# A change to a kernel

A Trainium2 kernel in raw Bass. Each change is traced through the code before it is run; then its result is given, and at the end why.

## The inputs

From the reference program:

~~~python
kernel_name = 'mk_xattn_ffn_d2_seqx_r4_5eabf1'
~~~

The reference program's inputs, by name, type and shape:

~~~text
x: float32 [16, 256, 256]
ctx_1024: float32 [16, 256, 256]
mask_1x1xSxS2_if1: int32 [1, 1, 256, 256]
L0_xattn_Wq: float32 [256, 256]
L0_xattn_bq: float32 [256]
L0_xattn_Wk: float32 [256, 256]
L0_xattn_bk: float32 [256]
L0_xattn_Wv: float32 [256, 256]
L0_xattn_bv: float32 [256]
L0_xattn_Wo: float32 [256, 256]
L0_xattn_bo: float32 [256]
L0_ffn_router_w: float32 [256, 16]
L0_ffn_router_b: float32 [16]
L0_ffn_gate_up_proj: float32 [16, 256, 512]
L0_ffn_gate_up_bias: float32 [16, 512]
L0_ffn_down_proj: float32 [16, 256, 256]
L0_ffn_down_bias: float32 [16, 256]
L1_xattn_Wq: float32 [256, 256]
L1_xattn_bq: float32 [256]
L1_xattn_Wk: float32 [256, 256]
L1_xattn_bk: float32 [256]
L1_xattn_Wv: float32 [256, 256]
L1_xattn_bv: float32 [256]
L1_xattn_Wo: float32 [256, 256]
L1_xattn_bo: float32 [256]
L1_ffn_w_gate: int32 [768, 256]
L1_ffn_w_up: int32 [768, 256]
L1_ffn_w_down: int32 [256, 768]
~~~

## The kernel

This version passes the check below. Parts that the changes do not touch are left out, as marked.

~~~python
from contextlib import ExitStack
import numpy as np
import concourse.bass as bass
from concourse import mybir
ALU = mybir.AluOpType
ACT = mybir.ActivationFunctionType
F32 = mybir.dt.float32
F32R = mybir.dt.float32r
F16 = mybir.dt.float16
BF16 = mybir.dt.bfloat16
I32 = mybir.dt.int32
U32 = mybir.dt.uint32
AX_X = mybir.AxisListType.X
P = 128
D = 256
KC = D // P
TOKENS = 4096
H = 16
E = 16
DH = D // H
UNIT = 256
UNITS = TOKENS // UNIT
QT = UNIT // P
EPS = 1e-5
MSTEP = 32768.0
# ... lines 26 to 31 stand in the diff
        @block.gpsimd
# ... lines 33 to 43 stand in the diff
        ps_s = ctx.enter_context(nc.psum_tensor(f"{tag}_ps_s", [P, 2, QT, UNIT], F32))
        ps_t = ctx.enter_context(nc.psum_tensor(f"{tag}_ps_t", [P, 2, QT, UNIT], F32))
        ps_o = ctx.enter_context(nc.psum_tensor(f"{tag}_ps_o", [P, 2, 2, UNIT], F32))
        ps_a = ctx.enter_context(nc.psum_tensor(f"{tag}_ps_a", [P, 2, UNIT], F32))
        ps_b = ctx.enter_context(nc.psum_tensor(f"{tag}_ps_b", [P, 2, UNIT], F32))
        w_raw = sb("w_raw", [P, 4, D])
        wq = sb("wq", [P, 2, KC, D], F32R)
        wk = sb("wk", [P, 2, KC, D], F32R)
        wv = sb("wv", [P, 2, KC, D], F32R)
        wo = sb("wo", [P, 2, 4, D], F32R)
        bq = sb("bq", [P, 2])
        bk = sb("bk", [P, 2])
        bv = sb("bv", [P, D])
# ... lines 57 to 64 stand in the diff
        cin = sb("cin", [P, 2, KC, UNIT])
        chi = sb("chi", [P, 2, KC, UNIT], F32R)
        clo = sb("clo", [P, 2, KC, UNIT], F32R)
        qs = sb("qs", [P, 2, 8, UNIT], F16)
        ks = sb("ks", [P, 2, 8, UNIT], F16)
        v1 = sb("v1", [P, 2, QT, H, 32])
        stats = sb("stats", [P, QT, 6])
        mv = sb("mv", [P, QT, 2])
        rstd = sb("rstd", [P, QT])
        xn = sb("xn", [P, QT, D])
        xhi = sb("xhi", [P, KC, UNIT], F32R)
        xlo = sb("xlo", [P, KC, UNIT], F32R)
# ... lines 77 to 85 stand in the diff
        yout = sb("yout", [P, 2, QT, D])
        w_loaded = sem("w_loaded")
# ... lines 88 to 93 stand in the diff
            @block.sync
            def _(sp):
                sp.dma_start(bq[:], w["bq"]).then_inc(const_loaded, 16)
# ... lines 97 to 104 stand in the diff
                    sp.dma_start(w_raw[:, 0:4 if name == "wo" else 2, :], w[name]).then_inc(w_loaded, 16)
            @block.gpsimd
            def _(pool):
                nc.gpsimd.memset(ident[:], 0.0).then_inc(gp, 1)
                nc.gpsimd.memset(ident16[:], 0.0).then_inc(gp, 1)
                nc.gpsimd.memset(v1[:], 1.0).then_inc(gp, 1)
                nc.gpsimd.memset(half[:], -0.5).then_inc(gp, 1)
                pool.wait_ge(gp, 4)
                for m in (ident, ident16):
                    nc.gpsimd.affine_select(out=m[:], in_=m[:], compare_op=ALU.not_equal, fill=1.0, base=0,
                                            pattern=[[-1, P]], channel_multiplier=1).then_inc(gp, 1)
# ... lines 116 to 122 stand in the diff
                    dve.wait_ge(w_loaded, 16 * (n + 1))
                    if name == "wq":
                        nc.vector.tensor_scalar(w_raw[:, 0:c], w_raw[:, 0:c], DH ** -0.5, None, ALU.mult).then_inc(const_ready, 1)
                        done += 1
                        dve.wait_ge(const_ready, done)
                    nc.vector.tensor_copy(dst[:, 0], w_raw[:, 0:c]).then_inc(const_ready, 1)
# ... lines 129 to 137 stand in the diff
        xn_done = sem("xn_done"); xt_done = sem("xt_done"); xhi_done = sem("xhi_done"); xlo_done = sem("xlo_done")
        chi_done = sem("chi_done"); clo_done = sem("clo_done"); xbo_done = sem("xbo_done")
        q_done = sem("q_done"); k_done = sem("k_done"); v_done = sem("v_done")
        qh_done = sem("qh_done"); ql_done = sem("ql_done"); kh_done = sem("kh_done"); kl_done = sem("kl_done")
        v1_done = sem("v1_done"); qs_stacked = sem("qs_stacked"); ks_stacked = sem("ks_stacked")
        s_done = sem("s_done"); max_done = sem("max_done"); mtr_done = sem("mtr_done"); mh_done = sem("mh_done")
# ... lines 144 to 156 stand in the diff
            step(-2, 0, False, False, True)
            step(-1, 1, False, True, True)
            with eng.Fori(0, UNITS // 2 - 1) as r:
# ... lines 160 to 163 left out
        def start(eng, sems):
            for s in sems:
                eng.sem_inc(s, CREDIT)
        with nc.Block() as block:
            @block.sync
            def _(sp):
                def load(u, b):
                    sp.wait_ge(xn_done, c1 + 2 * (u - 1))
                    sp.wait_ge(xbo_done, c1 + u - 1)
                    for q, view in enumerate(x_in(u)):
                        sp.dma_start(xin[:, b, q], view).then_inc(x_loaded[b], 16)
                    sp.wait_ge(clo_done, c1 + u - 1)
                    sp.sem_inc(apart, 1)
                    sp.dma_start(cin[:, b], ctx_t(u)).then_inc(ctx_loaded[b], 16)
                def step(u, b, t, s, p):
                    if not s and not t:
                        load(0, 0)
                        load(1, 1)
                    if s:
# ... lines 183 to 189 stand in the diff
                            sp.wait_ge(st_done, c1 + 16 * u + 16)
                            sp.sem_inc(apart, 1)
                        for dst, stacked, hi, lo, hi_done, lo_done, order in (
                                (qs, qs_stacked, 0, 1, qh_done, ql_done, (0, 2, 1)),
                                (ks, ks_stacked, 2, 3, kh_done, kl_done, (0, 1, 2))):
                            parts = (hi, lo, hi) if dst is qs else (hi, hi, lo)
                            sp.wait_ge(hi_done, c1 + u + 3)
                            for n in order:
                                if parts[n] == lo:
                                    sp.wait_ge(lo_done, c1 + u + 3)
                                for par in range(2):
                                    row = 64 * par + 16 * n
# ... lines 202 to 221 left out
                for b in range(2):
                    sp.wait_ge(stored[b], 16 + 32 * (UNITS // 2))
            @block.gpsimd
# ... lines 225 to 231 stand in the diff
                    pool.wait_ge(xn_done, c1 + 2 * n)
                    pool.sem_inc(apart, 1)
# ... lines 234 to 239 stand in the diff
                    nc.gpsimd.tensor_copy(chi[:, b], cin[:, b]).then_inc(chi_done, 1)
                    pool.wait_ge(chi_done, c1 + n + 1)
                    nc.gpsimd.tensor_tensor(clo[:, b], cin[:, b], chi[:, b].bitcast(F32), ALU.subtract).then_inc(clo_done, 1)
                    pool.wait_ge(x_loaded[b], (n - b) * 16 + 32)
                    pool.wait_ge(y_done, c1 + n - 1)
# ... lines 245 to 250 stand in the diff
                start(act, counters["act"])
# ... lines 252 to 370 stand in the diff
                                                           bv[:].rearrange("p (h d) -> p h d", d=DH), ALU.add)
                        last.then_inc(v1_done, 1)
                    if t:
                        dve.wait_ge(wo_done, c1 + u + 1)
                        dve.wait_ge(xbo_done, c1 + u + 1)
# ... lines 376 to 380 left out
                        nc.vector.tensor_tensor(yout[:, b], ps_b[:], xbo[:, b], ALU.add).then_inc(y_done, 1)
                run_units(dve, step)
            @block.tensor
            def _(pe):
                start(pe, counters["pe"])
                def three(out, pairs):
                    ops = [(x, y) for ah, al, bh, bl in pairs for x, y in ((ah, bh), (ah, bl), (al, bh))]
                    for i, (x, y) in enumerate(ops):
                        last = nc.tensor.matmul(out, x, y, start=i == 0, stop=i == len(ops) - 1)
# ... lines 390 to 459 stand in the diff
                        last.then_inc(v_done, 1)
# ... lines 461 to 472 stand in the diff
def routed_experts(nc, x_in, x_out, w):
    T = TOKENS // P
    C = 4
    CH = T // C
    K = 4
    R = SLOT_ROWS
# ... lines 479 to 482 left out
    with ExitStack() as ctx:
        def sb(name, shape, dt=F32):
            return ctx.enter_context(nc.sbuf_tensor(f"ex_{name}", shape, dt))
        def sem(name):
            return ctx.enter_context(nc.semaphore(f"ex_{name}"))
# ... lines 488 to 495 left out
        ident = sb("ident", [P, P]); ident16 = sb("ident16", [P, P], F16)
        apart = sem("apart")
        with ExitStack() as rctx:
            def rt(name, shape, dt=F32):
                return rctx.enter_context(nc.sbuf_tensor(f"rt_{name}", shape, dt))
            def rsem(name):
                return rctx.enter_context(nc.semaphore(f"rt_{name}"))
# ... lines 503 to 505 left out
            ps_t = rctx.enter_context(nc.psum_tensor("rt_ps_t", [P, 512], F32))
# ... lines 507 to 512 left out
            xin = rt("xin", [P, 2, C, D]); xn = rt("xn", [P, 2, C, D]); xh = rt("xh", [P, 2, C, 2, D], F16)
# ... lines 514 to 520 left out
            stats_done = rsem("stats_done"); mv_done = rsem("mv_done"); var_done = rsem("var_done"); rstd_done = rsem("rstd_done")
            xn_done = rsem("xn_done"); hi_done = rsem("hi_done"); lo_done = rsem("lo_done")
            xt_done = rsem("xt_done"); xt_copied = rsem("xt_copied"); lg_done = rsem("lg_done"); lg_added = rsem("lg_added")
# ... lines 524 to 530 left out
            with nc.Block() as block:
# ... lines 532 to 652 left out
                def _(pe):
# ... lines 654 to 667 left out
                    for s in (xt_done, lg_done):
                        pe.sem_inc(s, CREDIT)
                    chunks(pe, step)
            ex = rt("ex", [P, T, K]); total = rt("total", [P, T])
# ... lines 672 to 678 stand in the diff
            step_done = rsem("step_done"); ex_done = rsem("ex_done"); took_done = rsem("took_done"); rank_done = rsem("rank_done")
            lanes_done = rsem("lanes_done"); groups_done = rsem("groups_done"); added = rsem("added"); inverted = rsem("inverted")
            with nc.Block() as block:
                @block.vector
                def _(dve):
                    n = 0
                    def then(ins):
                        nonlocal n
                        n += 1
                        ins.then_inc(step_done, 1)
                        dve.wait_ge(step_done, n)
                    nc.vector.tensor_tensor(ex[:], best[:, :, 0:K], best[:, :, 0:1].to_broadcast([P, T, K]), ALU.subtract).then_inc(ex_done, 1)
# ... lines 691 to 707 left out
                    then(nc.vector.reduce_sum(tiles[:], over[:], axis=AX_X))
                    then(nc.vector.tensor_tensor_scan(end[:], one_e[:], tiles[:], 0.0, ALU.mult, ALU.add))
                    then(nc.vector.tensor_tensor(first[:], end[:], tiles[:], ALU.subtract))
                    then(nc.vector.tensor_scalar(first[:], first[:], float(R), None, ALU.mult))
                    then(nc.vector.tensor_tensor(rank[:], upto[:].rearrange("p e t -> p t e"), sums[:], ALU.subtract))
                    then(nc.vector.tensor_tensor(rank[:], rank[:], ps_r[:, 1].rearrange("p (t e) -> p t e", e=E), ALU.add))
                    then(nc.vector.tensor_tensor(rank[:], rank[:], first[:].unsqueeze(1).to_broadcast([P, T, E]), ALU.add))
# ... lines 715 to 728 stand in the diff
                            dve.wait_ge(added, t - 3)
                        nc.vector.tensor_tensor(at_lane[:, s], lanef[:, t].unsqueeze(2).to_broadcast([P, K, P]),
                                                row_iota[:].unsqueeze(1).to_broadcast([P, K, P]), ALU.is_equal).then_inc(lanes_done, 1)
                        for k in range(K):
                            nc.vector.tensor_scalar(at_group[:, s, k], half_iota[:], groupf[:, t, k:k + 1], token_id[:, t:t + 1],
                                                    ALU.is_equal, ALU.mult).then_inc(groups_done, 1)
                    then(nc.vector.tensor_tensor(past[:], end[0:1].unsqueeze(1).to_broadcast([1, TILES, E]),
# ... lines 736 to 759 left out
        with ExitStack() as cctx:
            def cb(name, shape, dt=F32):
                return cctx.enter_context(nc.sbuf_tensor(f"cp_{name}", shape, dt))
            def csem(name):
                return cctx.enter_context(nc.semaphore(f"cp_{name}"))
# ... lines 765 to 768 left out
            rows = cb("rows", [P, 2, 2, 2 * D], F16)
# ... lines 770 to 776 left out
            y_done = csem("y_done"); y_copied = csem("y_copied")
# ... lines 778 to 790 left out
            def at(i, each=1):
# ... lines 792 to 903 left out
        with ExitStack() as mctx:
            def mb(name, shape, dt=F32):
                return mctx.enter_context(nc.sbuf_tensor(f"cb_{name}", shape, dt))
            def msem(name):
                return mctx.enter_context(nc.semaphore(f"cb_{name}"))
            ps_s = mctx.enter_context(nc.psum_tensor("cb_ps_s", [P, 2, 512], F32))
# ... lines 910 to 998 left out
def gated_ffn(nc, x_in, x_out, w):
    U = 512
    UN = TOKENS // U
    QT = U // P
    HC = 768 // P
    S = float(np.float32(1.0 / 127.0))
    with ExitStack() as ctx:
        def sb(name, shape, dt=F32):
            return ctx.enter_context(nc.sbuf_tensor(f"ff_{name}", shape, dt))
        def sem(name):
            return ctx.enter_context(nc.semaphore(f"ff_{name}"))
# ... lines 1010 to 1017 left out
        ident = sb("ident", [P, P]); half = sb("half", [P, QT])
        xin = sb("xin", [P, 2, QT, D])
        xres = sb("xres", [P, 2, QT, D])
        stats = sb("stats", [P, QT, 6]); mv = sb("mv", [P, QT, 2]); rstd = sb("rstd", [P, QT])
        xn = sb("xn", [P, QT, D])
        xhi = sb("xhi", [P, KC, U], F32R); xlo = sb("xlo", [P, KC, U], F32R)
# ... lines 1024 to 1061 left out
        c1 = CREDIT
        x_loaded = [sem("x_loaded0"), sem("x_loaded1")]
        res_loaded = [sem("res_loaded0"), sem("res_loaded1")]
        stats_done = sem("stats_done"); mv_done = sem("mv_done"); rs1 = sem("rs1"); rstd_done = sem("rstd_done")
        xn_done = sem("xn_done"); xt_done = sem("xt_done"); xhi_done = sem("xhi_done"); xlo_done = sem("xlo_done")
# ... lines 1067 to 1086 left out
        with nc.Block() as block:
# ... lines 1088 to 1200 left out
            def _(pe):
                start(pe, counters["pe"])
                def step(u, b, n, g, d):
                    for j in range(HC):
# ... lines 1205 to 1214 left out
                        if d and j < 4:
# ... lines 1216 to 1218 left out
                            toks = slice(j * P, j * P + P)
# ... lines 1220 to 1232 left out
def build(nc, ins, out, only=None):
    x = ins["x"]
    scratch = lambda name: nc.dram_tensor(name, [TOKENS, D], F32, kind="Internal").ap()
    x1 = out if only == "L0" else scratch("x1")
    x2 = out if only == "MOE" else scratch("x2")
    x3 = out if only == "L1" else scratch("x3")
    def natural(a):
        return lambda u: [a[bass.ds(u * UNIT + q * P, P), :] for q in range(2)]
    def wide(a):
        return lambda u: a[bass.ds(u * 512, 512), :].rearrange("(q p) d -> p q d", p=P)
    def by_position(a):
        v = a.rearrange("(b n) d -> n b d", b=16)
        return lambda u: [v[bass.ds(u * 16 + 8 * q, 8)] for q in range(2)]
    def weights(layer):
        w = {n: ins[f"{layer}_{n}"] for n in ("wq", "wk", "wv", "wo", "bq", "bk", "bv", "bo")}
        for n in ("wq", "wk", "wv", "wo"):
            w[n] = w[n].rearrange("(c p) n -> p c n", p=P)
        return w
    def tiles(a):
        return a.rearrange("(q p) k -> p q k", p=P)
# ... lines 1253 to 1263 stand in the diff
def layout(i):
    a = {"x": i["x"].reshape(TOKENS, D)}
    ctx = i["ctx_1024"]
    a["ctxT0"] = ctx.transpose(2, 0, 1).reshape(D, TOKENS)
# ... lines 1268 to 1275 stand in the diff
            a[f"{layer}_b{n}"] = i[f"{layer}_xattn_b{n}"][_ORDER].reshape(2, P).T
        a[f"{layer}_wv"] = i[f"{layer}_xattn_Wv"].T
        wo = np.zeros((H, 2, DH, D), np.float32)
        wo[:, 0] = i[f"{layer}_xattn_Wo"].T.reshape(H, DH, D)
        a[f"{layer}_wo"] = wo.reshape(2 * D, D)
# ... lines 1281 to 1293 left out
def kernel(**inputs):
# ... lines 1295 to 1298 left out
    ins = {k[3:]: nc.dram_tensor(k, v.shape, mybir.dt.from_np(v.dtype), kind="ExternalInput").ap() for k, v in arrays.items()}
# ... lines 1300 to 1303 left out
~~~

## The check

Each version is built for the chip and then run in the instruction-level simulator with its race detector on. The run must end, and the outputs must be finite and agree with the reference within bounds. A version can fail by a data race, a semaphore race, a deadlock, NaN or inf, wrong values, a read of memory that it has not written, or a refusal by the build. The simulator fills memory that was never written with NaN and refuses most reads of bytes that still belong to an earlier tile.

## Change 1, to the kernel above

~~~diff
--- before.py
+++ after.py
@@ -26,6 +26,7 @@
 MASKED = 65280.0 * MSTEP
 SLOT_ROWS = 256
 TILES = 80
+LAG = 3
 CREDIT = 16
 def clear(nc, sems):
     with nc.Block() as block:
@@ -33,11 +34,14 @@
         def _(pool):
             for s in sems:
                 pool.sem_clear(s)
-def attention(nc, tag, x_in, x_out, ctx_t, w, mask_q, mask_k):
+def attention(nc, tag, x_in, x_out, ctx_t, w, masks, kinds):
     with ExitStack() as ctx:
         def sb(name, shape, dt=F32):
             return ctx.enter_context(nc.sbuf_tensor(f"{tag}_{name}", shape, dt))
         sems = []
+        span = P if kinds else UNIT
+        rows_s = 48 + (8 if kinds else 0)
+        rows_t = rows_s + 2
         def sem(name):
             sems.append(ctx.enter_context(nc.semaphore(f"{tag}_{name}")))
             return sems[-1]
@@ -57,8 +61,9 @@
         bo = sb("bo", [P, D])
         ident = sb("ident", [P, P])
         ident16 = sb("ident16", [P, P], BF16)
-        mraw = sb("mraw", [P, 2, QT, UNIT], I32)
-        mbias = sb("mbias", [P, 2, QT, UNIT], BF16)
+        if masks:
+            mraw = sb("mraw", [P, 2, QT, UNIT], I32)
+            mbias = sb("mbias", [P, 2, QT, UNIT], BF16)
         half = sb("half", [P, QT])
         xin = sb("xin", [P, 2, QT, D])
         xbo = sb("xbo", [P, 2, QT, D])
@@ -77,9 +82,9 @@
         nat = sb("nat", [P, 4, 2, UNIT], F16)
         mx = sb("mx", [P, QT, H])
         mt = sb("mt", [H, 2, UNIT], F16)
-        pt = sb("pt", [P, 4, QT, UNIT])
-        rec = sb("rec", [P, 2, UNIT])
-        recs = sb("recs", [P, 2, UNIT])
+        pt = sb("pt", [P, 8, QT, span])
+        rec = sb("rec", [P, UNIT])
+        recs = sb("recs", [P, UNIT])
         an = sb("an", [P, 2, UNIT])
         ahi = sb("ahi", [P, 4, UNIT], F32R)
         alo = sb("alo", [P, 4, UNIT], F32R)
@@ -88,6 +93,8 @@
         w_used = sem("w_used")
         const_loaded = sem("const_loaded")
         const_ready = sem("const_ready")
+        ks_set = sem("ks_set")
+        kinds_loaded = sem("kinds_loaded")
         gp = sem("gp_setup")
         apart = sem("apart")
         with nc.Block() as block:
@@ -97,8 +104,14 @@
                 sp.dma_start(bk[:], w["bk"]).then_inc(const_loaded, 16)
                 sp.dma_start(bv[:], w["bv"].partition_broadcast(P)).then_inc(const_loaded, 16)
                 sp.dma_start(bo[:], w["bo"].partition_broadcast(P)).then_inc(const_loaded, 16)
-                sp.dma_start(mraw[:, 0], mask_q).then_inc(const_loaded, 16)
-                sp.dma_start(mraw[:, 1], mask_k).then_inc(const_loaded, 16)
+                for i in range(2):
+                    if masks:
+                        sp.dma_start(mraw[:, i], masks[i]).then_inc(const_loaded, 16)
+                if kinds:
+                    sp.wait_ge(ks_set, 2)
+                    for par in range(2):
+                        for dst, rows in zip((qs, ks), kinds):
+                            sp.dma_start(dst[64 * par + 48:64 * par + 56].rearrange("p b j t -> p (b j t)"), rows).then_inc(kinds_loaded, 16)
                 for n, name in enumerate(("wq", "wk", "wv", "wo")):
                     if n:
                         sp.wait_ge(w_used, n)
@@ -116,7 +129,7 @@
             @block.vector
             def _(dve):
                 for top in (32, 96):
-                    nc.vector.memset(ks[top:top + 32], -MSTEP)
+                    nc.vector.memset(ks[top:top + 32], -MSTEP).then_inc(ks_set, 1)
                 done = 0
                 for n, (name, dst) in enumerate((("wq", wq), ("wk", wk), ("wv", wv), ("wo", wo))):
                     c = 4 if name == "wo" else 2
@@ -129,9 +142,12 @@
                     done += 1
                     dve.wait_ge(const_ready, done)
                     nc.vector.tensor_tensor(dst[:, 1], w_raw[:, 0:c], dst[:, 0].bitcast(F32), ALU.subtract).then_inc(w_used, 1)
-                dve.wait_ge(const_loaded, 96)
+                dve.wait_ge(const_loaded, 96 if masks else 64)
+                if kinds:
+                    dve.wait_ge(kinds_loaded, 64)
                 nc.vector.tensor_scalar(bq[:], bq[:], DH ** -0.5, None, ALU.mult)
-                nc.vector.tensor_scalar(mbias[:], mraw[:], 0.0, -MASKED, ALU.is_equal, ALU.mult)
+                if masks:
+                    nc.vector.tensor_scalar(mbias[:], mraw[:], 0.0, -MASKED, ALU.is_equal, ALU.mult)
         c1 = CREDIT
         x_loaded = [sem("x_loaded0"), sem("x_loaded1")]; ctx_loaded = [sem("ctx_loaded0"), sem("ctx_loaded1")]
         stats_done = sem("stats_done"); mv_done = sem("mv_done"); rs1 = sem("rs1"); rstd_done = sem("rstd_done")
@@ -144,13 +160,13 @@
         ml_done = sem("ml_done"); m_stacked = sem("m_stacked")
         st_done = sem("st_done"); exp_done = sem("exp_done"); pv_done = sem("pv_done")
         rec_done = sem("rec_done"); recs_done = sem("recs_done"); an_done = sem("an_done")
-        ahi_done = sem("ahi_done"); alo_done = sem("alo_done"); wo_done = sem("wo_done"); y_done = sem("y_done")
+        ahi_done = sem("ahi_done"); alo_done = sem("alo_done"); alo3_done = sem("alo3_done"); wo_done = sem("wo_done"); y_done = sem("y_done")
         stored = [sem("stored0"), sem("stored1")]
         counters = {
             "act": [xhi_done, qh_done, kh_done, mh_done, exp_done, ahi_done],
-            "dve": [stats_done, mv_done, xn_done, xlo_done, ql_done, kl_done, v1_done, max_done, ml_done,
-                    rec_done, recs_done, an_done, alo_done, y_done],
-            "pool": [rs1, rstd_done, chi_done, clo_done, xbo_done],
+            "dve": [stats_done, mv_done, xlo_done, ql_done, kl_done, v1_done, max_done, ml_done,
+                    rec_done, recs_done, an_done, alo3_done, y_done],
+            "pool": [rs1, rstd_done, xn_done, chi_done, clo_done, xbo_done, alo_done],
             "pe": [xt_done, q_done, k_done, v_done, s_done, mtr_done, st_done, pv_done, wo_done],
         }
         def run_units(eng, step):
@@ -183,7 +199,7 @@
                         for i, done in ((0, mh_done), (1, ml_done)):
                             sp.wait_ge(done, c1 + u + 2)
                             for par in range(2):
-                                row = 64 * par + 48 + i
+                                row = 64 * par + rows_s + i
                                 sp.dma_start(qs[row:row + 1, 1 - b], mt[8 * par:8 * par + 8, i, :]).then_inc(m_stacked, 16)
                     if p:
                         if t:
@@ -225,7 +241,12 @@
             def _(pool):
                 start(pool, counters["pool"])
                 def step(u, b, t, s, p):
+                    def part_low(g):
+                        pool.wait_ge(ahi_done, c1 + 4 * u + g + 1)
+                        nc.gpsimd.tensor_tensor(alo[:, g], an[:, g % 2], ahi[:, g].bitcast(F32), ALU.subtract).then_inc(alo_done, 1)
                     if not p:
+                        for g in range(3 if t else 0):
+                            part_low(g)
                         return
                     n = u + 2
                     pool.wait_ge(mv_done, c1 + 2 * n + 2)
@@ -234,6 +255,12 @@
                     nc.gpsimd.tensor_scalar(rstd[:], mv[:, :, 1], EPS, None, ALU.add).then_inc(rs1, 1)
                     pool.wait_ge(rs1, c1 + n + 1)
                     nc.gpsimd.tensor_tensor(rstd[:], rstd[:], half[:], ALU.pow).then_inc(rstd_done, 1)
+                    pool.wait_ge(rstd_done, c1 + n + 1)
+                    pool.wait_ge(xt_done, c1 + n)
+                    pool.sem_inc(apart, 1)
+                    for q in range(QT):
+                        nc.gpsimd.tensor_scalar(xn[:, q], xin[:, b, q], mv[:, q, 0:1], rstd[:, q:q + 1],
+                                                ALU.subtract, ALU.mult).then_inc(xn_done, 1)
                     pool.wait_ge(ctx_loaded[b], (n - b) * 8 + 16)
                     pool.wait_ge(v_done, c1 + n - 1)
                     pool.sem_inc(apart, 1)
@@ -245,6 +272,8 @@
                     for q in range(QT):
                         last = nc.gpsimd.tensor_tensor(xbo[:, b, q], xin[:, b, q], bo[:], ALU.add)
                     last.then_inc(xbo_done, 1)
+                    for g in range(3 if t else 0):
+                        part_low(g)
                 run_units(pool, step)
             @block.scalar
             def _(act):
@@ -252,119 +281,111 @@
                 def step(u, b, t, s, p):
                     def exps(h):
                         act.wait_ge(st_done, c1 + 16 * u + h + 1)
-                        act.wait_ge(pv_done, c1 + 16 * u + h - 3)
-                        nc.scalar.activation(pt[:, h % 4], ps_t[:, h % 2], ACT.Exp).then_inc(exp_done, 1)
+                        act.wait_ge(pv_done, c1 + 4 * u + h // 4 - 1)
+                        nc.scalar.activation(pt[:, h % 8], ps_t[:, h % 2, :, 0:span], ACT.Exp).then_inc(exp_done, 1)
                     def part_high(g):
-                        act.wait_ge(an_done, c1 + 2 * u + g + 1)
+                        act.wait_ge(an_done, c1 + 4 * u + g + 1)
                         act.wait_ge(wo_done, c1 + u)
-                        nc.scalar.copy(ahi[:, 2 * g:2 * g + 2], an[:]).then_inc(ahi_done, 1)
-                    for h in range(H):
-                        if t:
-                            exps(h)
-                        if h == 9 and p:
+                        nc.scalar.copy(ahi[:, g], an[:, g % 2]).then_inc(ahi_done, 1)
+                    def project_high(part, done, ps, bias, high_done):
+                        if s or t:
+                            act.wait_ge(qs_stacked, 96 * (u + 2))
+                            act.wait_ge(ks_stacked, 96 * (u + 2))
+                        act.wait_ge(done, c1 + u + 3)
+                        for m in range(2):
+                            last = nc.scalar.activation(nat[:, part, m], ps[:, m], ACT.Identity, bias=bias[:, m:m + 1])
+                        last.then_inc(high_done, 1)
+                    for step_h in range(H + LAG):
+                        if s and step_h == 18:
+                            act.wait_ge(mtr_done, c1 + u + 2)
+                            if t:
+                                act.wait_ge(m_stacked, 64 * (u + 1))
+                            nc.scalar.activation(mt[:, 0, :], ps_a[0:H, 0, :], ACT.Copy, scale=1.0 / MSTEP).then_inc(mh_done, 1)
+                        if t and step_h >= LAG:
+                            exps(step_h - LAG)
+                        if p and step_h == 9:
                             act.wait_ge(xt_done, c1 + u + 3)
                             act.wait_ge(q_done, c1 + u + 2)
                             nc.scalar.copy(xhi[:], ps_a[:]).then_inc(xhi_done, 1)
-                        if h == 12 and t:
-                            part_high(0)
-                    if s:
-                        act.wait_ge(mtr_done, c1 + u + 2)
-                        if not t:
-                            pass
-                        else:
-                            act.wait_ge(m_stacked, 64 * (u + 1))
-                        nc.scalar.activation(mt[:, 0, :], ps_b[0:H, 0, :], ACT.Copy, scale=1.0 / MSTEP).then_inc(mh_done, 1)
+                        if p and step_h == 12:
+                            project_high(0, q_done, ps_a, bq, qh_done)
+                        if p and step_h == 14:
+                            project_high(2, k_done, ps_b, bk, kh_done)
+                        if t and step_h in (11, 15):
+                            part_high((step_h - 11) // 4)
                     if t:
-                        part_high(1)
-                    if p:
-                        if s or t:
-                            act.wait_ge(qs_stacked, 96 * (u + 2))
-                            act.wait_ge(ks_stacked, 96 * (u + 2))
-                        act.wait_ge(q_done, c1 + u + 3)
-                        for m in range(2):
-                            last = nc.scalar.activation(nat[:, 0, m], ps_a[:, m], ACT.Identity, bias=bq[:, m:m + 1])
-                        last.then_inc(qh_done, 1)
-                        act.wait_ge(k_done, c1 + u + 3)
-                        for m in range(2):
-                            last = nc.scalar.activation(nat[:, 2, m], ps_b[:, m], ACT.Identity, bias=bk[:, m:m + 1])
-                        last.then_inc(kh_done, 1)
+                        part_high(2)
+                        part_high(3)
                 run_units(act, step)
             @block.vector
             def _(dve):
                 start(dve, counters["dve"])
                 def step(u, b, t, s, p):
                     n = u + 2
-                    def norm_a(g):
-                        dve.wait_ge(pv_done, c1 + 16 * u + 8 * g + 8)
-                        dve.wait_ge(recs_done, c1 + 2 * u + g)
-                        nc.vector.reciprocal(rec[:], ps_o[:, g]).then_inc(rec_done, 1)
-                    def norm_b(g):
-                        dve.wait_ge(rec_done, c1 + 2 * u + g + 1)
-                        dve.wait_ge(an_done, c1 + 2 * u + g)
+                    def normalise(g):
+                        dve.wait_ge(pv_done, c1 + 4 * u + g + 1)
+                        dve.wait_ge(recs_done, c1 + 4 * u + g)
+                        nc.vector.reciprocal(rec[:], ps_o[:, g // 2, g % 2]).then_inc(rec_done, 1)
+                        dve.wait_ge(rec_done, c1 + 4 * u + g + 1)
+                        dve.wait_ge(an_done, c1 + 4 * u + g)
                         dve.sem_inc(apart, 1)
                         nc.vector.stream_shuffle(recs[:], rec[:], [16 + i % 16 for i in range(32)]).then_inc(recs_done, 1)
-                        dve.wait_ge(recs_done, c1 + 2 * u + g + 1)
-                        dve.wait_ge(ahi_done, c1 + 2 * u + g)
-                        dve.wait_ge(alo_done, c1 + 2 * u + g)
-                        nc.vector.tensor_tensor(an[:], ps_o[:, g], recs[:], ALU.mult).then_inc(an_done, 1)
-                    def part_low(g):
-                        dve.wait_ge(ahi_done, c1 + 2 * u + g + 1)
-                        nc.vector.tensor_tensor(alo[:, 2 * g:2 * g + 2], an[:], ahi[:, 2 * g:2 * g + 2].bitcast(F32),
-                                                ALU.subtract).then_inc(alo_done, 1)
-                    for h in range(H):
-                        if s:
+                        dve.wait_ge(recs_done, c1 + 4 * u + g + 1)
+                        dve.wait_ge(ahi_done, c1 + 4 * u + g - 1)
+                        if g < 2:
+                            dve.wait_ge(alo_done, c1 + 3 * u)
+                            dve.wait_ge(alo3_done, c1 + u)
+                        else:
+                            dve.wait_ge(alo_done, c1 + 3 * u + g - 1)
+                        nc.vector.tensor_tensor(an[:, g % 2], ps_o[:, g // 2, g % 2], recs[:], ALU.mult).then_inc(an_done, 1)
+                    def project_low(part, hi_done, ps, bias, stacked, lo_done):
+                        dve.wait_ge(hi_done, c1 + n + 1)
+                        if s or t:
+                            dve.wait_ge(stacked, 96 * n)
+                        for m in range(2):
+                            last = nc.vector.scalar_tensor_tensor(nat[:, part, m], ps[:, m], bias[:, m:m + 1],
+                                                                  nat[:, part - 1, m], ALU.add, ALU.subtract)
+                        last.then_inc(lo_done, 1)
+                    for h in range(H + LAG):
+                        if s and h < H:
                             dve.wait_ge(s_done, c1 + 16 * (u + 1) + h + 1)
                             if h == 0:
                                 dve.wait_ge(mtr_done, c1 + u + 1)
-                            nc.vector.reduce_max(mx[:, :, 8 * (h % 2) + h // 2], ps_s[:, h % 2], AX_X).then_inc(max_done, 1)
+                            nc.vector.reduce_max(mx[:, :, 8 * (h % 2) + h // 2], ps_s[:, h % 2, :, 0:span], AX_X).then_inc(max_done, 1)
                         if p and h == 1:
                             dve.wait_ge(x_loaded[b], (n - b) * 16 + 32)
                             for q in range(QT):
                                 nc.vector.bn_stats(stats[:, q], xin[:, b, q]).then_inc(stats_done, 1)
                             for q in range(QT):
                                 dve.wait_ge(stats_done, c1 + 2 * n + 1 + q)
-                                dve.wait_ge(rstd_done, c1 + n)
+                                dve.wait_ge(xn_done, c1 + 2 * n)
                                 dve.sem_inc(apart, 1)
                                 nc.vector.bn_aggr(mv[:, q], stats[:, q]).then_inc(mv_done, 1)
-                        if p and h == 4:
-                            dve.wait_ge(rstd_done, c1 + n + 1)
-                            dve.wait_ge(xt_done, c1 + n)
-                            for q in range(QT):
-                                nc.vector.tensor_scalar(xn[:, q], xin[:, b, q], mv[:, q, 0:1], rstd[:, q:q + 1],
-                                                        ALU.subtract, ALU.mult).then_inc(xn_done, 1)
-                        if p and h == 9:
+                        if p and h == 10:
                             dve.wait_ge(xhi_done, c1 + n + 1)
                             dve.wait_ge(q_done, c1 + n)
                             nc.vector.tensor_tensor(xlo[:], ps_a[:], xhi[:].bitcast(F32), ALU.subtract).then_inc(xlo_done, 1)
-                        if t and h == 10:
-                            norm_a(0)
-                        if t and h == 11:
-                            norm_b(0)
-                        if t and h == 13:
-                            part_low(0)
+                        if p and h == 13:
+                            project_low(1, qh_done, ps_a, bq, qs_stacked, ql_done)
+                        if p and h == 15:
+                            project_low(3, kh_done, ps_b, bk, ks_stacked, kl_done)
+                        if t and h in (9, 13):
+                            normalise((h - 9) // 4)
                     if s:
                         dve.wait_ge(mh_done, c1 + u + 2)
                         if t:
                             dve.wait_ge(m_stacked, 64 * (u + 1))
-                        nc.vector.scalar_tensor_tensor(mt[:, 1, :], ps_b[0:H, 0, :], 1.0 / MSTEP, mt[:, 0, :],
+                        nc.vector.scalar_tensor_tensor(mt[:, 1, :], ps_a[0:H, 0, :], 1.0 / MSTEP, mt[:, 0, :],
                                                        ALU.mult, ALU.subtract).then_inc(ml_done, 1)
                     if t:
-                        norm_a(1)
-                        norm_b(1)
-                        part_low(1)
+                        normalise(2)
+                        normalise(3)
+                        dve.wait_ge(ahi_done, c1 + 4 * u + 4)
+                        nc.vector.tensor_tensor(alo[:, 3], an[:, 1], ahi[:, 3].bitcast(F32), ALU.subtract).then_inc(alo3_done, 1)
                     if p:
-                        for part, done, hi_done, ps, bias, lo_done in (
-                                (1, q_done, qh_done, ps_a, bq, ql_done), (3, k_done, kh_done, ps_b, bk, kl_done)):
-                            dve.wait_ge(hi_done, c1 + n + 1)
-                            if s or t:
-                                dve.wait_ge(qs_stacked if part == 1 else ks_stacked, 96 * n)
-                            for m in range(2):
-                                last = nc.vector.scalar_tensor_tensor(nat[:, part, m], ps[:, m], bias[:, m:m + 1],
-                                                                      nat[:, part - 1, m], ALU.add, ALU.subtract)
-                            last.then_inc(lo_done, 1)
                         dve.wait_ge(v_done, c1 + n + 1)
                         if t:
-                            dve.wait_ge(pv_done, c1 + 16 * u + 16)
+                            dve.wait_ge(pv_done, c1 + 4 * u + 4)
                         for q in range(QT):
                             last = nc.vector.tensor_tensor(v1[:, b, q, :, 0:DH],
                                                            ps_a[:, q].rearrange("p (h d) -> p h d", d=DH),
@@ -390,70 +411,83 @@
                     return last
                 def step(u, b, t, s, p):
                     n = u + 2
-                    def values(h):
-                        pe.wait_ge(exp_done, c1 + 16 * u + h + 1)
-                        if h % 8 == 0:
-                            pe.wait_ge(an_done, c1 + 2 * u + h // 8 - 1)
-                        j, i = h % 4, h // 4
+                    def values(g):
+                        pe.wait_ge(exp_done, c1 + 16 * u + 4 * g + 4)
+                        pe.wait_ge(an_done, c1 + 4 * u + g - 3)
                         for kt in range(QT):
-                            last = nc.tensor.matmul(ps_o[32 * j:32 * j + 32, i // 2, i % 2], v1[:, b, kt, h],
-                                                    pt[:, h % 4, kt], start=kt == 0, stop=kt == QT - 1,
-                                                    tile_position=(0, 32 * j))
+                            for j in range(4):
+                                h = 4 * g + j
+                                out = ps_o[32 * j:32 * j + 32, g // 2, g % 2]
+                                if kinds:
+                                    last = nc.tensor.matmul(out[:, kt * P:kt * P + P], v1[:, b, kt, h], pt[:, h % 8, kt],
+                                                            start=True, stop=True, tile_position=(0, 32 * j))
+                                else:
+                                    last = nc.tensor.matmul(out, v1[:, b, kt, h], pt[:, h % 8, kt],
+                                                            start=kt == 0, stop=kt == QT - 1, tile_position=(0, 32 * j))
                         last.then_inc(pv_done, 1)
-                    for h in range(H):
-                        base = 64 * (h % 2)
-                        if s:
+                    for step_h in range(H + LAG):
+                        if s and step_h < H:
+                            h, base = step_h, 64 * (step_h % 2)
                             if h == 0:
                                 pe.wait_ge(qs_stacked, 96 * (u + 2))
                                 pe.wait_ge(ks_stacked, 96 * (u + 2))
                             pe.wait_ge(max_done, c1 + 16 * (u + 1) + h - 1)
                             for q in range(QT):
-                                nc.tensor.matmul(ps_s[:, h % 2, q], ident16[:], mbias[:, 0, q], start=True, stop=False)
-                                last = nc.tensor.matmul(ps_s[:, h % 2, q], qs[base:base + 48, 1 - b, h // 2, q * P:q * P + P],
-                                                        ks[base:base + 48, 1 - b, h // 2, :], start=False, stop=True)
+                                if masks:
+                                    nc.tensor.matmul(ps_s[:, h % 2, q], ident16[:], mbias[:, 0, q], start=True, stop=False)
+                                seen = slice(q * P, q * P + P) if kinds else slice(0, UNIT)
+                                last = nc.tensor.matmul(ps_s[:, h % 2, q, 0:span], qs[base:base + rows_s, 1 - b, h // 2, q * P:q * P + P],
+                                                        ks[base:base + rows_s, 1 - b, h // 2, seen], start=not masks, stop=True)
                             last.then_inc(s_done, 1)
-                        if t:
+                        if t and step_h >= LAG:
+                            h = step_h - LAG
+                            base = 64 * (h % 2)
                             if h == 0:
                                 pe.wait_ge(m_stacked, 64 * (u + 1))
                             pe.wait_ge(exp_done, c1 + 16 * u + h - 1)
                             for k in range(QT):
-                                nc.tensor.matmul(ps_t[:, h % 2, k], ident16[:], mbias[:, 1, k], start=True, stop=False)
-                                last = nc.tensor.matmul(ps_t[:, h % 2, k], ks[base:base + 50, b, h // 2, k * P:k * P + P],
-                                                        qs[base:base + 50, b, h // 2, :], start=False, stop=True)
+                                if masks:
+                                    nc.tensor.matmul(ps_t[:, h % 2, k], ident16[:], mbias[:, 1, k], start=True, stop=False)
+                                seen = slice(k * P, k * P + P) if kinds else slice(0, UNIT)
+                                last = nc.tensor.matmul(ps_t[:, h % 2, k, 0:span], ks[base:base + rows_t, b, h // 2, k * P:k * P + P],
+                                                        qs[base:base + rows_t, b, h // 2, seen], start=not masks, stop=True)
                             last.then_inc(st_done, 1)
-                            if h >= 2:
-                                if h == 2:
+                            if h in (5, 9, 13):
+                                if h == 5:
                                     pe.wait_ge(v1_done, c1 + u + 1)
-                                values(h - 2)
-                        if p and h == 7:
+                                values((h - 5) // 4)
+                        if p and step_h == 7:
                             pe.wait_ge(xn_done, c1 + 2 * n + 2)
                             pe.wait_ge(v1_done, c1 + n)
                             for q in range(QT):
                                 for c in range(KC):
                                     last = nc.tensor.transpose(ps_a[:, c, q * P:q * P + P], xn[:, q, c * P:c * P + P], ident[:])
                             last.then_inc(xt_done, 1)
+                        if p and step_h == 11:
+                            pe.wait_ge(xlo_done, c1 + n + 1)
+                            for m in range(2):
+                                cols = slice(m * P, m * P + P)
+                                last = three(ps_a[:, m], [(wq[:, 0, c, cols], wq[:, 1, c, cols], xhi[:, c], xlo[:, c]) for c in range(KC)])
+                            last.then_inc(q_done, 1)
+                        if p and step_h == 13:
+                            pe.wait_ge(clo_done, c1 + n + 1)
+                            pe.wait_ge(y_done, c1 + u)
+                            for m in range(2):
+                                cols = slice(m * P, m * P + P)
+                                last = three(ps_b[:, m], [(wk[:, 0, c, cols], wk[:, 1, c, cols], chi[:, b, c], clo[:, b, c]) for c in range(KC)])
+                            last.then_inc(k_done, 1)
+                        if s and step_h == 17:
+                            pe.wait_ge(max_done, c1 + 16 * (u + 1) + 16)
+                            pe.wait_ge(ql_done, c1 + n + 1 if p else c1 + n)
+                            pe.wait_ge(v1_done, c1 + n)
+                            for q in range(QT):
+                                last = nc.tensor.transpose(ps_a[0:H, 0, q * P:q * P + P], mx[:, q, :], ident[:])
+                            last.then_inc(mtr_done, 1)
                     if t:
-                        values(14)
-                        values(15)
-                    if s:
-                        pe.wait_ge(max_done, c1 + 16 * (u + 1) + 16)
-                        pe.wait_ge(y_done, c1 + u)
-                        for q in range(QT):
-                            last = nc.tensor.transpose(ps_b[0:H, 0, q * P:q * P + P], mx[:, q, :], ident[:])
-                        last.then_inc(mtr_done, 1)
+                        values(3)
                     if p:
-                        pe.wait_ge(xlo_done, c1 + n + 1)
-                        for m in range(2):
-                            cols = slice(m * P, m * P + P)
-                            last = three(ps_a[:, m], [(wq[:, 0, c, cols], wq[:, 1, c, cols], xhi[:, c], xlo[:, c]) for c in range(KC)])
-                        last.then_inc(q_done, 1)
-                        pe.wait_ge(clo_done, c1 + n + 1)
+                        pe.wait_ge(ql_done, c1 + n + 1)
                         pe.wait_ge(ml_done, c1 + u + 2 if s else c1)
-                        for m in range(2):
-                            cols = slice(m * P, m * P + P)
-                            last = three(ps_b[:, m], [(wk[:, 0, c, cols], wk[:, 1, c, cols], chi[:, b, c], clo[:, b, c]) for c in range(KC)])
-                        last.then_inc(k_done, 1)
-                        pe.wait_ge(ql_done, c1 + n + 1)
                         for q in range(QT):
                             toks = slice(q * P, q * P + P)
                             last = three(ps_a[:, q], [(chi[:, b, c, toks], clo[:, b, c, toks], wv[:, 0, c], wv[:, 1, c]) for c in range(KC)])
@@ -461,12 +495,14 @@
                     if t:
                         if p:
                             pe.wait_ge(kl_done, c1 + n + 1)
-                        elif s:
-                            pe.wait_ge(ml_done, c1 + u + 2)
-                        pe.wait_ge(alo_done, c1 + 2 * u + 2)
+                        pe.wait_ge(alo_done, c1 + 3 * u + 3)
                         for q in range(QT):
                             toks = slice(q * P, q * P + P)
-                            last = three(ps_b[:, q], [(ahi[:, i, toks], alo[:, i, toks], wo[:, 0, i], wo[:, 1, i]) for i in range(4)])
+                            for g in range(4):
+                                if g == 3 and q == 0:
+                                    pe.wait_ge(alo3_done, c1 + u + 1)
+                                for i, (x, y) in enumerate(((ahi, 0), (ahi, 1), (alo, 0))):
+                                    last = nc.tensor.matmul(ps_b[:, q], x[:, g, toks], wo[:, y, g], start=g + i == 0, stop=g + i == 5)
                         last.then_inc(wo_done, 1)
                 run_units(pe, step)
         clear(nc, sems)
@@ -672,7 +708,7 @@
             hot = rt("hot", [P, T, K, E]); prod = rt("prod", [P, T, K, E]); took = rt("took", [P, T, E], BF16)
             sums = rt("sums", [P, T, E]); upto = rt("upto", [P, E, T]); rank = rt("rank", [P, T, E])
             over = rt("over", [P, E, E]); tiles = rt("tiles", [P, E]); end = rt("end", [P, E]); first = rt("first", [P, E])
-            posf = rt("posf", [P, T, K]); lane = rt("lane", [P, T, K], U32); group = rt("group", [P, T, K], U32)
+            posf = rt("posf", [P, T, K]); lane = rt("lane", [P, T, K], U32);
             lanef = rt("lanef", [P, T, K], F16); groupf = rt("groupf", [P, T, K])
             past = rt("past", [1, TILES, E]); owner = rt("owner", [1, TILES]); tokenf = rt("tokenf", [P, NH])
             at_lane = rt("at_lane", [P, 4, K, P], F16); at_group = rt("at_group", [P, 4, K, NH], F16)
@@ -715,14 +751,10 @@
                     then(nc.vector.tensor_tensor(prod[:], hot[:], rank[:].unsqueeze(2).to_broadcast([P, T, K, E]), ALU.mult))
                     then(nc.vector.reduce_sum(posf[:], prod[:], axis=AX_X))
                     then(nc.vector.tensor_copy(pos[:], posf[:]))
-                    nc.vector.tensor_scalar(lane[:], pos[:], P - 1, None, ALU.bitwise_and).then_inc(step_done, 1)
-                    then(nc.vector.tensor_scalar(group[:], pos[:], 7, None, ALU.logical_shift_right))
-                    n += 1
-                    dve.wait_ge(step_done, n)
-                    nc.vector.tensor_copy(lanef[:], lane[:]).then_inc(step_done, 1)
-                    then(nc.vector.tensor_copy(groupf[:], group[:]))
-                    n += 1
-                    dve.wait_ge(step_done, n)
+                    then(nc.vector.tensor_scalar(lane[:], pos[:], P - 1, None, ALU.bitwise_and))
+                    then(nc.vector.tensor_copy(lanef[:], lane[:]))
+                    then(nc.vector.tensor_tensor(groupf[:], posf[:], lanef[:], ALU.subtract))
+                    then(nc.vector.tensor_scalar(groupf[:], groupf[:], 1.0 / P, None, ALU.mult))
                     for t in range(T):
                         s = t % 4
                         if t >= 4:
@@ -1253,11 +1285,11 @@
     def ctx_units(a):
         return lambda u: a[:, bass.ds(u * UNIT, UNIT)].rearrange("(c p) t -> p c t", p=P)
     if only in (None, "L0"):
-        attention(nc, "l0", natural(x), natural(x1), ctx_units(ins["ctxT0"]), weights("L0"), tiles(ins["mask"]), tiles(ins["maskT"]))
+        attention(nc, "l0", natural(x), natural(x1), ctx_units(ins["ctxT0"]), weights("L0"), (tiles(ins["mask"]), tiles(ins["maskT"])), None)
     if only in (None, "MOE"):
         routed_experts(nc, ins["x1in"] if only else x1, x2, ins)
     if only in (None, "L1"):
-        attention(nc, "l1", by_position(ins["x1in"] if only else x2), by_position(x3), ctx_units(ins["ctxT1"]), weights("L1"), tiles(ins["near"]), tiles(ins["near"]))
+        attention(nc, "l1", by_position(ins["x1in"] if only else x2), by_position(x3), ctx_units(ins["ctxT1"]), weights("L1"), None, (ins["kinds_q"], ins["kinds_k"]))
     if only in (None, "FFN"):
         gated_ffn(nc, wide(ins["x1in"] if only else x3), wide(out), ins)
 _ORDER = np.array([(4 * jj + 2 * m + par) * DH + d for m in range(2) for par in range(2) for d in range(DH) for jj in range(4)])
@@ -1268,8 +1300,9 @@
     a["ctxT1"] = ctx.transpose(2, 1, 0).reshape(D, TOKENS)
     a["mask"] = i["mask_1x1xSxS2_if1"][0, 0]
     a["maskT"] = a["mask"].T
-    pos = np.arange(UNIT) // 16
-    a["near"] = (pos[:, None] == pos[None, :]).astype(np.int32)
+    at = np.tile(np.arange(8)[:, None] == np.arange(P)[None, :] // 16, (1, 2 * 8 * UNIT // P))
+    a["kinds_q"] = np.where(at, MSTEP, 0).astype(np.float16)
+    a["kinds_k"] = np.where(at, 0, -MASKED / MSTEP).astype(np.float16)
     for layer in ("L0", "L1"):
         for n in ("q", "k"):
             a[f"{layer}_w{n}"] = i[f"{layer}_xattn_W{n}"].T[:, _ORDER]
~~~

### Trace

1. Hunks in order.
 - `LAG = 3`; `clear` is unchanged.
 - `attention` takes `masks, kinds`; adds `span`, `rows_s`, `rows_t`.
 - `mraw`/`mbias` become conditional; `pt` grows to 8 slots of `span`; `rec`/`recs` lose a dimension.
 - New semaphores `ks_set`, `kinds_loaded`, `alo3_done`. Kinds DMAs go into `qs`/`ks` rows 48 to 55 of each half.
 - `xn_done` and `alo_done` move to the Pool counters.
 - SP: the `mt` rows go to `rows_s + i`.
 - Pool: computes `xn`, and `alo` groups 0 to 2 through `part_low`.
 - ACT: a loop of H+LAG trips; `project_high` and `part_high` per group of four heads.
 - DVE: `normalise(g)`, `project_low`, group 3 of `alo`.
 - PE: `values(g)` per four heads, lagged `st`; q/k projections inside the loop; `mtr` in `ps_a`; `wo` written out.
 - Experts: `group` is dropped, `groupf` is computed from `posf` and `lanef`.
 - `build`/`layout`: `kinds_q`, `kinds_k` replace `near`.

2. Setup with kinds. Are rows 48 to 55 written once and in order? `memset(ks[top:top + 32], -MSTEP).then_inc(ks_set, 1)` runs twice, and SP waits `ks_set, 2` before the four DMAs. DVE then waits `kinds_loaded, 64`, which is 4 x 16. The tile is [8,128] repeated 2*8*256/128 = 32 times, so 4096 columns, equal to 2*8*256. `-MASKED / MSTEP` is -65280, exact in fp16. A mismatch of kinds gives -65280 x 32768, equal to `-MASKED`; a match gives 0. The `mt` rows become 56 and 57, where `ks` holds -MSTEP. `const_loaded` is 64 without masks: bq, bk, bv, bo. This closes.

3. Does `span = P` lose keys? The old `near` used `pos = arange(256)//16`, so queries in tile q match only keys in tile q. `seen` picks that same tile. `values` writes `out[:, kt*P:kt*P+P]` with `start=True`, one matmul per half, so nothing needs accumulating. For layer 0, kt=0 clears and kt=1 adds in each quadrant j, with no other start in that quadrant between them. This closes.

4. `ps_a` reuse in PE: the transpose at trip 7, q at 11 after `xlo_done`, `mtr` at 17 after `ql_done`, v after `ml_done` and `ql_done`. `ps_b`: k at 13 waits `y_done, c1 + u`, and the earlier `kl` read is covered by `ks_stacked` at trip 0, since stacking needs `kl_done`. `wo` waits `kl_done`. These close.

5. `ps_o` banks: each index `g // 2` is one 2 KiB bank holding two groups. `values(g)` waits `an_done, c1 + 4 * u + g - 3`, so it waits only for the normalise four groups back. Is `values(3)` ordered against `normalise(2)` in bank 1? `normalise(2)` waits `pv_done, c1 + 4*u + 3`; `values(3)` waits `exp_done` 16u+16 and `an_done` 4u. Neither wait orders the pair, so the DVE reciprocal on `ps_o[:, 1, 0]` may meet PE writes to `ps_o[:, 1, 1]`. The Trainium skill (PSUM page) says two engines on one bank and quadrant at once collide even at disjoint columns. The overlap depends on timing: DVE first does `ml`, while ACT does `exps(15)`. The pair `values(1)`/`normalise(0)` is ordered while `s` is true, because PE trip 12 waits `max_done` 16(u+1)+11, which follows `normalise(0)` in the DVE queue. So there is a possible bank conflict at group 3.

6. `an`/`ahi`/`alo` counters. `normalise(2)` needs `alo_done` 3u+1, so Pool's `part_low(0)` must have finished; `normalise(3)` needs 3u+2. `normalise(0)` and `normalise(1)` need 3u and `alo3_done` u. The byte reuse of `an[:, g % 2]` is covered. The question left is whether Pool can reach `part_low` in time.

7. Pool program at the first step with t, s and p all true, u=0, b=0, n=2. In order: `mv_done`, `rstd`, `xn`, `chi`, `clo`, then `pool.wait_ge(x_loaded[b], (n - b) * 16 + 32)`, then `pool.wait_ge(y_done, c1 + n - 1)`, then `xbo`, then `for g in range(3 if t else 0): part_low(g)`. The wait on `y_done` is c1 + 1 = 17.
 - `y_done` starts at CREDIT = 16 (`start` with the "dve" counters).
 - Its increment is DVE's `tensor_tensor(yout[:, b], ps_b[:], xbo[:, b], ...)`, inside `if t`. Steps -2 and -1 have t False, so the value is 16 on entering u=0.
 - The value 17 therefore needs the y of step 0 itself.

8. Can the y of step 0 occur first? DVE waits `wo_done, c1 + u + 1` = 17. PE's `wo` waits `alo_done, c1 + 3*u + 3` = 19. `alo_done` is incremented only in Pool's `part_low`, which starts at 16 and whose step-0 calls stand after the `y_done` wait. Even earlier, DVE blocks in `normalise(2)` on `alo_done` 17. The steps with p and without t issue no `part_low`, so no earlier increments exist. The cycle is: Pool waits for y, y waits for `wo`, and `wo` waits for Pool.

9. Could the wait be looser than read? `xbo[:, b]` for unit 2 reuses the slot of unit 0, which y of step 0 reads, so c1 + n - 1 is indeed that reuse guard. For n=0 and n=1 it asks c1-1 and c1, met by the credit. PE's `y_done, c1 + u` for k agrees that u completions precede step u. The omitted lines of `run_units` and the five lines before y show nothing, but the printed increment is one per t step and a credit of exactly 16 is matched by c1. In the code before, DVE did `alo`, so Pool had nothing after the wait that y needed.

10. Does anything let DVE reach y without Pool? `alo3_done` is DVE's own, but it follows `normalise(3)`, which also needs `alo_done`. No.

11. Remaining places. Pool `xn` waits `xt_done, c1 + n`, and `mv` is protected by `xn_done, c1 + 2*n`. In the experts, `posf - lanef` is a multiple of 128 and scaling by 1/128 is exact; each instruction is followed by its wait in `then`. `lanef` is fp16 with values up to 127, which is exact. These close.

12. Weighing: the Pool cycle at step u=0 of layer 0 holds on every schedule, as the in-order Pool queue waits for a result that needs its own later instructions. The bank 1 overlap of step 5 falls in the same step and is only possible by timing. The forecast is a hang, with a bank conflict as the lesser chance.

Verdict before the run: it deadlocks (chance of passing: 3 in 100).

### Result

The version failed with a data race.

~~~text
PsumBankConflict: PSUM bank conflict (core 0): PE WRITE(l0_ps_o) and the earlier DVE READ(l0_ps_o) both use PSUM bank 5, partitions 0-31, and nothing orders them: the earlier instruction is DVE instruction #85 and engine PE is only synchronized with DVE instructions through #81.
Prior Instruction I-1296 : DVE Reciprocal wait:S[l0_recs_done]>=R[DVE_tmp_1261] out=[dt.float32@l0_rec_set:[[256, 128], [1, 256]]] in=[dt.float32@l0_ps_o_set+512:[[1024, 128], [1, 256]]]  update:S[l0_rec_done]++1
Current Instruction I-2195 :  PE Matmult wait:S[l0_an_done]>=R[PE_tmp_2192] out=[dt.float32@l0_ps_o_set+768:[[1024, 32], [1, 256]]] in=[dt.float32@l0_pt_set+2048:[[4096, 128], [1, 256]], dt.float32@l0_v1_set+384:[[2048, 128], [1, 32]]] start_tensor_calc=True stop_tensor_calc=False tile_size=(128, 32) tile_position=(0, 0) 
~~~

## Trying a fix

Step 5: DVE's Reciprocal at `+512` is `normalise(2)`, PE's Matmult at `+768` is `values(3)`, both in bank 5. Each group must wait for the previous normalise. Steps 7 and 8 hold too: `part_low` must precede Pool's `y_done` wait.

~~~diff
--- before.py
+++ after.py
@@ -269,10 +269,10 @@
                     nc.gpsimd.tensor_tensor(clo[:, b], cin[:, b], chi[:, b].bitcast(F32), ALU.subtract).then_inc(clo_done, 1)
                     pool.wait_ge(x_loaded[b], (n - b) * 16 + 32)
+                    for g in range(3 if t else 0):
+                        part_low(g)
                     pool.wait_ge(y_done, c1 + n - 1)
                     for q in range(QT):
                         last = nc.gpsimd.tensor_tensor(xbo[:, b, q], xin[:, b, q], bo[:], ALU.add)
                     last.then_inc(xbo_done, 1)
-                    for g in range(3 if t else 0):
-                        part_low(g)
                 run_units(pool, step)
             @block.scalar
@@ -414,5 +414,5 @@
                     def values(g):
                         pe.wait_ge(exp_done, c1 + 16 * u + 4 * g + 4)
-                        pe.wait_ge(an_done, c1 + 4 * u + g - 3)
+                        pe.wait_ge(an_done, c1 + 4 * u + g)
                         for kt in range(QT):
                             for j in range(4):
~~~

`values(g)` now follows every DVE read of group g-1, so no read of a bank meets its second group. `normalise(2)` needs `values(2)`, `mtr` and `part_low(0)`, none of which needs `values(3)`, and Pool reaches `part_low` before the y wait. `xbo` already had to follow this step's y, so its place costs no new dependency. The risk left is a cycle through unseen SP lines or another fault hidden behind these. Chance of passing: 85 in 100.

The patched version passed the check.

The pass confirms the two edits together; neither was run alone, so the Pool hang is derived from code, not shown, and the patched version was not run on a chip. The bank fault is cured with more order than needed. "Each group must wait for the previous normalise" is too wide: only odd groups share its bank. Group 2 also waits for `normalise(1)`, in the other bank, giving up that overlap.

## Why change 1 failed

The rule that decides the case is on the PSUM page of the Trainium skill: a PE write and a DVE read of one bank and quadrant need an ordering, whatever the columns.

In the kernel before the change, each normalisation read a whole bank and the next eight heads wrote the other one, and the `an_done` wait at every eighth head guarded its reuse.

The rule for the Pool edit is that an in-order queue must not wait for a result that needs its own later instructions. Before the change DVE computed `alo`, so Pool had nothing behind its `y_done` wait that y needed.

A chip could be harmed too: the PSUM page measures `PSUM_COLLISION` and wrong reads when the two accesses overlap. Whether they overlap here depends on timing, which no chip run has shown.

The trace in hindsight. Step 5 found the exact pair, but step 12 ranked it too low as "only possible by timing". The message objects because "nothing orders them", so the two accesses need not overlap.

Step 8 says DVE "blocks in `normalise(2)` on `alo_done` 17". The reciprocal stands before that wait in the printed function. Nor does any printed wait before `values(3)` at u=0 need `part_low`: `exps(15)` and the lower `an_done` count are reachable, and `clo_done` precedes Pool's `y_done` wait. Both accesses can therefore run even if Pool already stands at its `y_done` wait.

The Pool cycle of steps 7 and 8 follows from the printed lines.

Step 5 cleared `values(1)`/`normalise(0)` only while `s` is true. Without `s` the printed waits left that pair unordered as well; the new `an_done` count orders it too.

To carry over. When a change packs separately synchronised groups into one PSUM bank, check each write against the reads of the neighbouring group. If a deadlock is also found, list which unordered accesses execute before its blocking wait.
